# A change to a kernel

A Trainium2 kernel in Tile. Each change is traced through the code before it is run; then its result is given, and at the end why.

## The kernel

This version passes the check below.

~~~python
from contextlib import ExitStack
import concourse.bass as bass
import concourse.tile as tile
from concourse import mybir
from concourse.bass import ds, ts
from concourse.masks import make_identity, make_upper_triangular
from concourse._compat import with_exitstack
F32 = mybir.dt.float32
I32 = mybir.dt.int32
U32 = mybir.dt.uint32
AF = mybir.ActivationFunctionType
ALU = mybir.AluOpType
AX = mybir.AxisListType
P = 128
HEADS = 16
HD = 16
LN_EPS = 1e-5
DEN_EPS = 1e-6
@with_exitstack
def kernel_body(
    ctx: ExitStack,
    tc: tile.TileContext,
    x: bass.AP,
    wq: bass.AP,
    wk: bass.AP,
    wv: bass.AP,
    wo: bass.AP,
    bq: bass.AP,
    bk: bass.AP,
    bv: bass.AP,
    bo: bass.AP,
    rw: bass.AP,
    w1: bass.AP,
    b1: bass.AP,
    w2: bass.AP,
    b2: bass.AP,
    out: bass.AP,
):
    nc = tc.nc
    B, S, D = x.shape
    E, _, F = w1.shape
    TB = 512
    NT = TB // P
    NCC = D // P
    NFC = F // P
    NB = S // TB
    NG = 4
    HH = HEADS // 2
    W = 32
    ST = 256
    NS = ST // P
    ROUND_ENDS = (3, 4, 6, 8, 10, 12, 14, NB * B)
    ROUNDS = []
    for n in ROUND_ENDS:
        upto = max(0, -(-(2 * n * TB - E * (ST - 1)) // ST))
        if n == NB * B:
            upto = (2 * n * TB + E * (ST - 1)) // ST
        ROUNDS.append(upto - sum(ROUNDS))
    CAP = NB * B * TB + ST
    SPARE = E * CAP
    T = NB * B * TB
    R = D + 4
    const = ctx.enter_context(tc.tile_pool(name="const", bufs=1))
    wpool = ctx.enter_context(tc.tile_pool(name="weights", bufs=1))
    att = ctx.enter_context(tc.tile_pool(name="att", bufs=1))
    grp = ctx.enter_context(tc.tile_pool(name="grp", bufs=2))
    moe = ctx.enter_context(tc.tile_pool(name="moe", bufs=2))
    small = ctx.enter_context(tc.tile_pool(name="small", bufs=2))
    dram = ctx.enter_context(tc.tile_pool(name="dram", bufs=1, space=bass.MemoryType.DRAM))
    psum = ctx.enter_context(tc.tile_pool(name="psum", bufs=7, space=bass.MemoryType.PSUM))
    ps_s = ctx.enter_context(tc.tile_pool(name="ps_s", bufs=1, space=bass.MemoryType.PSUM))
    in_order = ctx.enter_context(ExitStack())
    in_order.enter_context(tc.manual_schedule(engines={mybir.EngineType.SP}))
    def bank(shape, name):
        return psum.tile(shape, F32, tag="ps", name=name)
    blocks = [(b, i * TB) for b in range(B) for i in range(NB)]
    def load_x(n: int):
        b, s0 = blocks[n]
        xt = att.tile([P, NT, D], F32, tag="x", bufs=4, name=f"x_{n}")
        step = P if n == 0 else TB
        for i in range(0, TB, step):
            (nc.sync if n == 0 and i // P % 2 == 0 else nc.scalar).dma_start(
                xt[:, i // P : (i + step) // P, :],
                x[b, s0 + i : s0 + i + step, :].rearrange("(t p) d -> p t d", p=P),
            )
        return xt
    xs = {0: load_x(0)}
    def load_square(w, name, queue, more=0):
        t = wpool.tile([P, NCC, D + more], F32, tag=name, name=name)
        queue.dma_start(t[:, :, 0:D], w.rearrange("(cc p) o -> p cc o", p=P))
        return t
    rw_sb = const.tile([P, NCC, E], F32, tag="rw", name="rw_sb")
    nc.scalar.dma_start(rw_sb, rw.rearrange("(cc p) e -> p cc e", p=P))
    wk_sb = load_square(wk, "wk_sb", nc.scalar)
    bk_sb = const.tile([P, NCC], F32, tag="bk", name="bk_sb")
    nc.sync.dma_start(bk_sb, bk)
    wq_sb = load_square(wq, "wq_sb", nc.sync)
    bq_sb = const.tile([P, NCC], F32, tag="bq", name="bq_sb")
    nc.sync.dma_start(bq_sb, bq)
    wv_sb = load_square(wv, "wv_sb", nc.sync, E)
    bv_bc = const.tile([P, D], F32, tag="bv", name="bv_bc")
    nc.sync.dma_start(bv_bc, bv.partition_broadcast(P))
    bo_bc = const.tile([P, D], F32, tag="bo", name="bo_bc")
    nc.sync.dma_start(bo_bc, bo.partition_broadcast(P))
    wo_sb = load_square(wo, "wo_sb", nc.sync, E)
    b1_sb = const.tile([P, E * NFC], F32, tag="b1", name="b1_sb")
    nc.sync.dma_start(b1_sb, b1)
    ident = const.tile([P, P], F32, tag="ident", name="ident")
    make_identity(nc, ident)
    neghalf = const.tile([P, NT], F32, tag="neghalf", name="neghalf")
    nc.vector.memset(neghalf, -0.5)
    def ins_of(i):
        return getattr(i, "ins", i)
    BEHIND = mybir.DependencyInfo(
        mybir.DependencyClass.NoSync, mybir.DependencyReason.SCHED_ONLY
    )
    def follow(inst, other):
        tc.add_manual_dep(
            ins_of(inst), ins_of(other).name, BEHIND, reason="order of issue"
        )
    QUIET = ROUND_ENDS[0] + 2
    def layernorm(src, dst, root_of=None, power=False, behind=None, first=False, last=None):
        st = small.tile([P, NT, 6], F32, tag="st", name="st")
        mv = small.tile([P, NT, 2], F32, tag="mv", name="mv")
        for t in range(NT):
            i = nc.vector.bn_stats(st[:, t, :], src[:, t, :])
            if behind:
                follow(i, behind[0])
            nc.vector.bn_aggr(mv[:, t, :], st[:, t, :])
        rstd = small.tile([P, NT], F32, tag="rstd", name="rstd")
        i = nc.vector.tensor_scalar_add(rstd, mv[:, :, 1], LN_EPS)
        if last is not None:
            follow(i, last)
        if power:
            root = small.tile([P, NT], F32, tag="root", name="root")
            nc.gpsimd.tensor_tensor(root, rstd, neghalf, ALU.pow)
        else:
            half = small.tile([P, NT], I32, tag="half", name="half")
            nc.vector.tensor_single_scalar(
                half, rstd.bitcast(I32), 1, op=ALU.logical_shift_right
            )
            guess = small.tile([P, NT], I32, tag="guess", name="guess")
            nc.vector.tensor_scalar(guess, half, -1.0, float(0x5F3759DF), ALU.mult, ALU.add)
            root = guess.bitcast(F32)
            error = small.tile([P, NT], F32, tag="error", name="error")
            for _ in range(3):
                nc.vector.scalar_tensor_tensor(error, root, -0.5, root, ALU.mult, ALU.mult)
                nc.vector.tensor_tensor(error, error, rstd, ALU.mult)
                nc.vector.scalar_tensor_tensor(root, error, 1.5, root, ALU.add, ALU.mult)
        if root_of is not None:
            nc.vector.tensor_tensor(root_of, rstd, root, ALU.mult)
        rstd = root
        shift = small.tile([P, NT], F32, tag="shift", name="shift")
        i = nc.vector.scalar_tensor_tensor(
            shift, mv[:, :, 0], -1.0, rstd, ALU.mult, ALU.mult
        )
        if behind is not None:
            behind[:] = [i]
        for t in range(NT):
            if t % 2 and not first:
                nc.scalar.activation(
                    dst[:, t, :], src[:, t, :], AF.Identity,
                    bias=shift[:, t : t + 1], scale=rstd[:, t : t + 1],
                )
                continue
            nc.vector.tensor_scalar(
                dst[:, t, :], src[:, t, :], mv[:, t, 0:1], rstd[:, t : t + 1],
                ALU.subtract, ALU.mult,
            )
        return rstd
    entered = {}
    turn = []
    def enter(n: int):
        xt = xs.pop(n)
        xn = att.tile([P, NT, D], F32, tag="xn", bufs=2, name=f"xn_{n}")
        std = small.tile([P, NT], F32, tag="std", bufs=3, name=f"std_{n}")
        layernorm(xt, xn, std, n <= QUIET, turn if n <= QUIET else None, n == 0)
        nc.gpsimd.tensor_tensor(
            xt, xt, bo_bc.unsqueeze(1).to_broadcast([P, NT, D]), ALU.add
        )
        entered[n] = xt, xn, std
    enter(0)
    causal = const.tile([P, P], F32, tag="causal", name="causal")
    make_upper_triangular(nc, causal)
    ones = const.tile([P, P], F32, tag="ones", name="ones")
    nc.vector.memset(ones, 1.0)
    before = const.tile([P, P], F32, tag="before", name="before")
    nc.vector.tensor_tensor(before, causal, ident, ALU.subtract)
    own = const.tile([P, HH, HD], F32, tag="own", name="own")
    nc.gpsimd.memset(own, 1.0)
    nc.gpsimd.affine_select(
        out=own, in_=own, compare_op=ALU.is_ge, fill=0.0, base=0,
        pattern=[[-HD, HH], [0, HD]], channel_multiplier=1,
    )
    nc.gpsimd.affine_select(
        out=own, in_=own, compare_op=ALU.is_ge, fill=0.0, base=HD - 1,
        pattern=[[HD, HH], [0, HD]], channel_multiplier=-1,
    )
    heads = const.tile([P, NCC, W], F32, tag="heads", name="heads")
    nc.vector.memset(heads, 0.0)
    for m in range(NCC):
        nc.vector.tensor_copy(heads[:, m, m * HH : (m + 1) * HH], own[:, :, 0])
    spread = const.tile([P, NCC, HH, HD], F32, tag="spread", name="spread")
    nc.gpsimd.memset(spread, 0.0)
    for t in range(NT):
        nc.gpsimd.affine_select(
            out=spread, in_=spread, compare_op=ALU.not_equal, fill=1.0, base=-W * t,
            pattern=[[-HH, NCC], [-1, HH], [0, HD]], channel_multiplier=1,
        )
    parity = const.tile([P, 2], F32, tag="parity", name="parity")
    for par in range(2):
        nc.vector.tensor_reduce(parity[:, par : par + 1], own[:, par::2, 0], AX.X, ALU.add)
    prio = const.tile([P, E], F32, tag="prio", name="prio")
    for e in range(E):
        nc.vector.memset(prio[:, e : e + 1], float(E - e))
    NK = max(max(ROUNDS), CAP // ST + 1) + 1
    count = const.tile([P, NK], F32, tag="count", name="count")
    nc.gpsimd.iota(
        count, pattern=[[1, NK]], base=0, channel_multiplier=0,
        allow_small_or_imprecise_dtypes=True,
    )
    vpads = []
    for i in range(2):
        vp = const.tile([P, NT, HH, 2 * W], F32, tag=f"vpad{i}", name=f"vpad_{i}")
        nc.gpsimd.memset(vp, 0.0)
        vpads.append(vp)
    state_ps = ps_s.tile([P, NCC, 2, HD], F32, tag="state", name="state_ps")
    rows = dram.tile([SPARE + CAP, R], F32, tag="rows", name="rows")
    out_rows = out.rearrange("b s d -> (b s) d")
    none = const.tile([P, NS, R], F32, tag="none", name="none")
    nc.gpsimd.memset(none, 0.0)
    nc.gpsimd.memset(none[:, :, D : D + 1], float(T))
    token = const.tile([P, NT], F32, tag="token", name="token")
    nc.gpsimd.iota(
        token, pattern=[[P, NT]], base=0, channel_multiplier=1,
        allow_small_or_imprecise_dtypes=True,
    )
    writes = []
    stored = []
    added = [[]]
    AFTER = mybir.DependencyInfo(mybir.DependencyClass.Sync, mybir.DependencyReason.DATA)
    def apart(inst, key):
        tc.declare_no_dep(inst, group=key, reason="disjoint rows")
        tc.add_to_no_dep_group(key, inst)
    def after(inst, others):
        for o in others:
            tc.add_manual_dep(inst, o.name, AFTER, reason="rows written before")
    cleared = []
    def clear_rows():
        first = rows.rearrange("(e c) d -> e c d", c=CAP)[:, 0:ST, :]
        i = ins_of(nc.sync.dma_start(
            first.rearrange("e (p a) d -> p e (a d)", a=NS),
            none.rearrange("p a d -> p (a d)").unsqueeze(1).to_broadcast([P, E + 1, NS * R]),
        ))
        apart(i, "none")
        cleared.append(i)
    def transposed(src, dst, name):
        for cc in range(NCC):
            pt = bank([P, NT, P], f"pt_{name}")
            for t in range(NT):
                nc.tensor.transpose(pt[:, t, :], src[:, t, ts(cc, P)], ident)
            nc.scalar.copy(dst[:, cc, :], pt.rearrange("p t i -> p (t i)"))
    def elu1(ps, bias, dst):
        ex = att.tile([P, TB], F32, tag="ex", bufs=2, name="ex")
        nc.scalar.activation(ex, ps, AF.Exp, bias=bias)
        nc.scalar.activation(dst, ps, AF.Relu, bias=bias)
        nc.vector.scalar_tensor_tensor(dst, ex, 1.0, dst, ALU.min, ALU.add)
    made = {}
    divided = [None]
    zlast = [None]
    def centre_router():
        ps = bank([P, E], "ps_mean")
        for cc in range(NCC):
            nc.tensor.matmul(
                ps, ones, rw_sb[:, cc, :], start=(cc == 0), stop=(cc == NCC - 1)
            )
        for cc in range(NCC):
            nc.vector.scalar_tensor_tensor(
                wv_sb[:, cc, D : D + E], ps, -1.0 / D, rw_sb[:, cc, :], ALU.mult, ALU.add
            )
    borw = const.tile([P, E], F32, tag="borw", name="borw")
    def apply_router():
        for src, name in ((wo_sb, "wo"), (bo_bc.unsqueeze(1), "bo")):
            N = NCC if name == "wo" else 1
            pt = bank([P, NCC, N, P], f"pt_{name}")
            for oc in range(NCC):
                for c in range(N):
                    nc.tensor.transpose(pt[:, oc, c, :], src[:, c, ts(oc, P)], ident)
            turn = att.tile([P, NCC, N, P], F32, tag="ex", bufs=2, name=f"turned_{name}")
            nc.scalar.copy(turn, pt)
            po = bank([P, N, E], f"po_{name}")
            for c in range(N):
                for oc in range(NCC):
                    nc.tensor.matmul(
                        po[:, c, :], turn[:, oc, c, :], wv_sb[:, oc, D : D + E],
                        start=(oc == 0), stop=(oc == NCC - 1),
                    )
            dst = wo_sb[:, :, D : D + E] if name == "wo" else borw.unsqueeze(1)
            nc.vector.tensor_copy(dst, po)
    def stage_a(n: int):
        b, s0 = blocks[n]
        if n not in entered:
            enter(n)
            yield
        xt, xn, std = entered.pop(n)
        if n + 1 < len(blocks):
            xs[n + 1] = load_x(n + 1)
        xnT = att.tile([P, NCC, TB], F32, tag="xnT", name=f"xnT_{n}")
        transposed(xn, xnT, "xn")
        if n == 0:
            centre_router()
        yield
        qT = att.tile([P, NCC, TB], F32, tag="qT", name=f"qT_{n}")
        kT = att.tile([P, NCC, TB], F32, tag="kT", bufs=2, name=f"kT_{n}")
        for w, bias, dst in ((wk_sb, bk_sb, kT), (wq_sb, bq_sb, qT)):
            for m in range(NCC):
                pp = bank([P, TB], "pp")
                for cc in range(NCC):
                    nc.tensor.matmul(
                        pp, w[:, cc, ts(m, P)], xnT[:, cc, :],
                        start=(cc == 0), stop=(cc == NCC - 1),
                    )
                elu1(pp, bias[:, m : m + 1], dst[:, m, :])
            yield
        z = att.tile([P, NCC, TB], F32, tag="z", name=f"z_{n}")
        carry = small.tile([P, NCC], F32, tag="carry", name=f"carry_{n}")
        for m in range(NCC):
            nc.vector.tensor_tensor_scan(
                z[:, m, :], kT[:, m, :], kT[:, m, :],
                0.0 if s0 == 0 else zlast[0][:, m : m + 1], ALU.add, ALU.bypass,
            )
        nc.vector.tensor_copy(carry, z[:, :, TB - 1])
        zlast[0] = carry
        i = nc.vector.tensor_tensor(z, z, qT, ALU.mult)
        if n > 0:
            turn[:] = [i]
        vp = vpads[n % 2]
        vp_v = vp.rearrange("p t q (s d) -> p t q s d", s=4)[:, :, :, 0::3, :]
        share = small.tile([P, NT, E], F32, tag="share", bufs=3, name=f"share_{n}")
        for t in range(NT):
            pv = bank([P, D + E], "pv")
            for cc in range(NCC):
                nc.tensor.matmul(
                    pv, xnT[:, cc, ts(t, P)], wv_sb[:, cc, :],
                    start=(cc == 0), stop=(cc == NCC - 1),
                )
            nc.vector.tensor_tensor(
                vp_v[:, t],
                pv[:, 0:D].rearrange("p (q s d) -> p q s d", s=2, d=HD),
                bv_bc.rearrange("p (q s d) -> p q s d", s=2, d=HD),
                ALU.add,
            )
            nc.scalar.activation(
                share[:, t, :], pv[:, D : D + E], AF.Copy, scale=std[:, t : t + 1]
            )
        yield
        k_tok = att.tile([P, NT, D], F32, tag="k_tok", bufs=2, name=f"k_tok_{n}")
        for t2 in range(NT // 2):
            pk = bank([P, 2, D], "pk")
            for j in range(2):
                for m in range(NCC):
                    nc.tensor.transpose(
                        pk[:, j, ts(m, P)], kT[:, m, ts(2 * t2 + j, P)], ident
                    )
            nc.scalar.copy(k_tok[:, 2 * t2 : 2 * t2 + 2, :], pk)
        if n < QUIET:
            enter(n + 1)
        yield
        pd = bank([P, P], "pd")
        for m in range(NCC):
            for t in range(NT):
                nc.tensor.matmul(
                    pd[W * t : W * t + W, :], heads[:, m, :], z[:, m, ts(t, P)],
                    start=(m == 0), stop=(m == NCC - 1), skip_group_check=True,
                    tile_position=(0, W * t),
                )
        rden = small.tile([P, P], F32, tag="rden", name="rden")
        nc.vector.tensor_scalar_add(rden, pd, DEN_EPS)
        nc.vector.reciprocal(rden, rden)
        yield
        yield
        qs = att.tile([P, NCC, TB], F32, tag="qs", bufs=2, name=f"qs_{n}")
        prs = [bank([P, NCC, P], f"pr_{t}") for t in range(NT)]
        for m in range(NCC):
            for t in range(NT):
                part = slice(W * t, W * t + W)
                nc.tensor.matmul(
                    prs[t][:, m, :], spread[part, m], rden[part, :], start=True, stop=True,
                    tile_position=(W * t, 0),
                )
        for t in range(NT):
            divided[0] = nc.vector.tensor_tensor(
                qs[:, :, ts(t, P)], qT[:, :, ts(t, P)], prs[t], ALU.mult
            )
        made[n] = (xt, kT, qs, k_tok, vp, vp_v, share)
        yield
    summed = {}
    sstate = [None]
    def stage_b(n: int):
        b, s0 = blocks[n]
        xt, kT, qs, k_tok, vp, vp_v, share = made.pop(n)
        vT = att.tile([P, NCC, TB], F32, tag="vT", bufs=2, name=f"vT_{n}")
        if s0 == 0:
            st = small.tile([P, NCC, NG, 2 * HD], F32, tag="S", bufs=2, name=f"S_{n}")
            nc.vector.memset(st, 0.0)
            sstate[0] = st
        def scores(c):
            qM = att.tile([P, NCC, 2, P], F32, tag="qM", bufs=2, name="qM")
            for par in range(2):
                nc.scalar.activation(
                    qM[:, :, par, :], qs[:, :, ts(c, P)], AF.Copy,
                    scale=parity[:, par : par + 1],
                )
            at = att.tile([P, NG, NCC, 2, P], F32, tag="at", bufs=2, name="at")
            sc = [bank([P, NCC, 2, P], f"sc_{g}") for g in range(NG)]
            for m in range(NCC):
                for g in range(NG):
                    part = slice(W * g, W * g + W)
                    nc.tensor.matmul(
                        sc[g][:, m, :, :], kT[part, m, ts(c, P)], qM[part, m, :, :],
                        start=True, stop=True,
                    )
            for g in range(NG):
                nc.vector.tensor_tensor(
                    at[:, g].rearrange("p m r i -> p (m r) i"),
                    sc[g].rearrange("p m r i -> p (m r) i"),
                    causal.unsqueeze(1).to_broadcast([P, NCC * 2, P]),
                    ALU.mult,
                )
            return at
        yield
        at = scores(0)
        yield
        for c in range(NT):
            nxt = scores(c + 1) if c + 1 < NT else None
            yield
            st = sstate[0]
            pn = bank([P, NCC, P], "pn")
            for m in range(NCC):
                nc.tensor.matmul(
                    pn[:, m, :], st[:, m].rearrange("p g d -> p (g d)"), qs[:, m, ts(c, P)],
                    start=(m == 0), stop=False, skip_group_check=True,
                )
            for m in range(NCC):
                for par in range(2):
                    for g in range(NG):
                        nc.tensor.matmul(
                            pn[W * g : W * g + W, m, :],
                            vp[:, c, NG * m + g, W * par : W * par + W],
                            at[:, g, m, par, :],
                            start=False, stop=(par == 1), skip_group_check=True,
                            tile_position=(0, W * g),
                        )
            nc.scalar.copy(vT[:, :, ts(c, P)], pn)
            if s0 + (c + 1) * P < S:
                for m in range(NCC):
                    for g in range(NG):
                        nc.tensor.matmul(
                            state_ps[W * g : W * g + W, m],
                            k_tok[:, c, P * m + W * g : P * m + W * g + W],
                            vp_v[:, c, NG * m + g],
                            start=(s0 == 0 and c == 0 and m == 0), stop=True,
                            skip_group_check=True, tile_position=(0, W * g),
                        )
                st = small.tile(
                    [P, NCC, NG, 2 * HD], F32, tag="S", bufs=2, name=f"S_{n}_{c}"
                )
                nc.vector.tensor_tensor(
                    st,
                    state_ps.rearrange("p m r d -> p m (r d)").unsqueeze(2).to_broadcast(
                        [P, NCC, NG, 2 * HD]
                    ),
                    own.rearrange("p (g r) d -> p g (r d)", r=2).unsqueeze(1).to_broadcast(
                        [P, NCC, NG, 2 * HD]
                    ),
                    ALU.mult,
                )
                sstate[0] = st
            at = nxt
            yield
        summed[n] = (xt, vT, share)
    bases = const.tile([P, E], F32, tag="base", name="bases")
    nc.vector.tensor_scalar_mul(bases, count[:, 0:E], float(CAP))
    ends = const.tile([P, E, 2 * NT + 1], F32, tag="ends", name="ends")
    nc.vector.tensor_copy(ends[:, :, 0], bases)
    taken = const.tile([P, E], F32, tag="taken", name="taken")
    nc.vector.memset(taken, 0.0)
    keepone = const.tile([P, E, 2 * NT + 1], F32, tag="keepone", name="keepone")
    nc.vector.memset(keepone, 1.0)
    nc.vector.memset(keepone[:, :, 0:1], 0.0)
    def stage_c(n: int):
        b, s0 = blocks[n]
        xt, vT, lg = summed.pop(n)
        if n == 0:
            apply_router()
        x1 = xt
        nc.vector.tensor_tensor(
            lg, lg, borw.unsqueeze(1).to_broadcast([P, NT, E]), ALU.add
        )
        for t in range(NT):
            px = bank([P, D + E], "px")
            for cc in range(NCC):
                nc.tensor.matmul(
                    px, vT[:, cc, ts(t, P)], wo_sb[:, cc, :],
                    start=(cc == 0), stop=(cc == NCC - 1),
                )
            nc.vector.tensor_tensor(x1[:, t, :], px[:, 0:D], xt[:, t, :], ALU.add)
            nc.vector.tensor_tensor(lg[:, t, :], px[:, D : D + E], lg[:, t, :], ALU.add)
        i = ins_of(nc.scalar.dma_start(
            out[b, s0 : s0 + TB, :].rearrange("(t p) d -> p t d", p=P), x1
        ))
        apart(i, "out")
        stored.append(i)
        yield
        sel = small.tile([P, NT, 2, E], F32, tag="sel", name="sel")
        def wide(v):
            return v.unsqueeze(2).to_broadcast([P, NT, E])
        prio_b = prio.unsqueeze(1).to_broadcast([P, NT, E])
        tops = []
        for r in range(2):
            top = small.tile([P, NT], F32, tag=f"top{r}", name="top")
            nc.vector.tensor_reduce(top, lg, AX.X, ALU.max)
            eq = small.tile([P, NT, E], F32, tag=f"eq{r}", name="eq")
            nc.vector.tensor_tensor(eq, lg, wide(top), ALU.is_equal)
            nc.vector.tensor_tensor(eq, eq, prio_b, ALU.mult)
            first = small.tile([P, NT], F32, tag=f"first{r}", name="first")
            nc.vector.tensor_reduce(first, eq, AX.X, ALU.max)
            selected = nc.vector.tensor_tensor(
                sel[:, :, r, :], eq, wide(first), ALU.is_equal
            )
            if r == 0:
                nc.vector.scalar_tensor_tensor(
                    lg, sel[:, :, 0, :], -3.0e38, lg, ALU.mult, ALU.add
                )
            tops.append(top)
        yield
        xn2 = att.tile([P, NT, R], F32, tag="xn2", bufs=3, name=f"xn2_{n}")
        rstd = layernorm(
            x1, xn2[:, :, 0:D], last=selected if n == len(blocks) - 1 else None
        )
        ed = small.tile([P, NT], F32, tag="ed", name="ed")
        nc.vector.tensor_tensor(ed, tops[0], tops[1], ALU.subtract)
        nc.vector.tensor_tensor(ed, ed, rstd, ALU.mult)
        nc.scalar.activation(xn2[:, :, D + 2], ed, AF.Tanh, scale=0.5)
        nc.vector.tensor_scalar(
            xn2[:, :, D + 1], xn2[:, :, D + 2], -0.5, 0.5, ALU.mult, ALU.add
        )
        nc.vector.tensor_scalar_add(xn2[:, :, D], token, float(n * TB))
        chosen = small.tile([P, NT, E], F32, tag="chosen", name="chosen")
        nc.vector.tensor_tensor(
            chosen, sel[:, :, 0, :],
            count[:, 0:E].unsqueeze(1).to_broadcast([P, NT, E]), ALU.mult,
        )
        nc.vector.tensor_reduce(xn2[:, :, D + 3], chosen, AX.X, ALU.add)
        yield
        sel_f = sel.rearrange("p t k e -> p (t k e)")
        M = 2 * NT
        pc = bank([P, 2, M, E], "pc")
        i = nc.tensor.matmul(
            pc[:, 0].rearrange("p m e -> p (m e)"), before, sel_f, start=True, stop=True
        )
        if n == len(blocks) - 1:
            follow(i, multiplied[0])
        nc.tensor.matmul(
            pc[:, 1].rearrange("p m e -> p (m e)"), ones, sel_f, start=True, stop=True
        )
        nc.vector.tensor_copy(
            ends[:, :, 1 : M + 1].rearrange("p e m -> p m e"), pc[:, 1]
        )
        upto = small.tile([P, E, M + 1], F32, tag="upto", name="upto")
        nc.vector.tensor_tensor_scan(
            upto.rearrange("p e m -> p (e m)"), keepone.rearrange("p e m -> p (e m)"),
            ends.rearrange("p e m -> p (e m)"), 0.0, ALU.mult, ALU.add,
        )
        at_slot = small.tile([P, M, E], F32, tag="at_slot", name="at_slot")
        nc.vector.tensor_tensor(
            at_slot, pc[:, 0], upto[:, :, 0:M].rearrange("p e m -> p m e"), ALU.add
        )
        nc.vector.tensor_tensor(
            at_slot, at_slot, sel.rearrange("p t k e -> p (t k) e"), ALU.mult
        )
        slot_f = small.tile([P, M], F32, tag="slot_f", name="slot_f")
        nc.vector.tensor_reduce(slot_f, at_slot, AX.X, ALU.add)
        slots = small.tile([P, M], U32, tag="slots", name="slots")
        nc.vector.tensor_copy(slots, slot_f)
        nc.vector.tensor_copy(ends[:, :, 0], upto[:, :, M])
        for k in range(2):
            for t in range(NT):
                s = ins_of(nc.gpsimd.indirect_dma_start(
                    out=rows[:, :],
                    out_offset=bass.IndirectOffsetOnAxis(
                        ap=slots[:, 2 * t + k : 2 * t + k + 1], axis=0
                    ),
                    in_=xn2[:, t, :], in_offset=None,
                ))
                apart(s, "rows")
                after(s, cleared)
                writes.append(s)
        yield
    holding = []
    def plan(r: int):
        N = ROUNDS[r]
        last = r == len(ROUNDS) - 1
        num = small.tile([P, E], F32, tag="num", name="num")
        i = nc.vector.tensor_tensor(num, ends[:, :, 0], bases, ALU.subtract)
        if not last:
            follow(i, divided[0])
        J = CAP // ST
        steps = small.tile([P, J], F32, tag="steps", name="steps")
        nc.vector.tensor_scalar(
            steps, count[:, 0:J], float(ST), 0.0 if last else float(ST - 1), ALU.mult, ALU.add
        )
        more = small.tile([P, E, J], F32, tag="more", bufs=1, name="more")
        nc.vector.tensor_tensor(
            more, num.unsqueeze(2).to_broadcast([P, E, J]),
            steps.unsqueeze(1).to_broadcast([P, E, J]), ALU.is_gt,
        )
        have = small.tile([P, E], F32, tag="have", name="have")
        nc.vector.tensor_reduce(have, more, AX.X, ALU.add)
        nc.vector.tensor_tensor(have, have, taken, ALU.subtract)
        cum = small.tile([P, E], F32, tag="cum", name="cum")
        nc.vector.tensor_tensor_scan(cum, have, have, 0.0, ALU.add, ALU.bypass)
        take = small.tile([P, E], F32, tag="take", name="take")
        nc.vector.tensor_tensor(take, have, cum, ALU.subtract)
        nc.vector.tensor_scalar(take, take, float(N), 0.0, ALU.add, ALU.max)
        nc.vector.tensor_tensor(take, take, have, ALU.min)
        nc.vector.tensor_tensor_scan(cum, take, take, 0.0, ALU.add, ALU.bypass)
        row0 = small.tile([P, E], F32, tag="row0", name="row0")
        nc.vector.tensor_tensor(row0, take, cum, ALU.subtract)
        nc.vector.tensor_tensor(row0, row0, taken, ALU.add)
        nc.vector.scalar_tensor_tensor(row0, row0, float(ST), bases, ALU.mult, ALU.add)
        nc.vector.tensor_tensor(taken, taken, take, ALU.add)
        cnt = count[:, 0:N]
        hot = small.tile([P, N, E], F32, tag="hot", bufs=1, name="hot")
        nc.vector.tensor_tensor(
            hot, cum.unsqueeze(1).to_broadcast([P, N, E]),
            cnt.unsqueeze(2).to_broadcast([P, N, E]), ALU.is_le,
        )
        te = grp.tile([P, N], F32, tag="te", name=f"te_{r}")
        nc.vector.tensor_reduce(te, hot, AX.X, ALU.add)
        nc.vector.tensor_scalar_min(te, te, float(E - 1))
        nc.vector.tensor_tensor(
            hot, te.unsqueeze(2).to_broadcast([P, N, E]),
            count[:, 0:E].unsqueeze(1).to_broadcast([P, N, E]), ALU.is_equal,
        )
        prod = small.tile([P, N, E], F32, tag="prod", bufs=1, name="prod")
        nc.vector.tensor_tensor(
            prod, hot, row0.unsqueeze(1).to_broadcast([P, N, E]), ALU.mult
        )
        off = small.tile([P, N], F32, tag="off", name="off")
        nc.vector.tensor_reduce(off, prod, AX.X, ALU.add)
        nc.vector.scalar_tensor_tensor(off, cnt, float(ST), off, ALU.mult, ALU.add)
        behind = None
        if last:
            nc.vector.tensor_scalar(num, num, -float(ST), 0.0, ALU.add, ALU.max)
            nc.vector.tensor_tensor(num, num, bases, ALU.add)
            nc.vector.tensor_tensor(
                prod, hot, num.unsqueeze(1).to_broadcast([P, N, E]), ALU.mult
            )
            final = small.tile([P, N], F32, tag="final", bufs=1, name="final")
            nc.vector.tensor_reduce(final, prod, AX.X, ALU.add)
            nc.vector.tensor_tensor(final, off, final, ALU.min)
            behind = grp.tile([P, N], F32, tag="behind", bufs=1, name="behind")
            nc.vector.tensor_tensor(behind, off, final, ALU.subtract)
            off = final
            full = small.tile([P, N], F32, tag="full", name="full")
            nc.vector.tensor_tensor(
                full, cum[:, E - 1 : E].to_broadcast([P, N]), cnt, ALU.is_gt
            )
            nc.vector.scalar_tensor_tensor(off, off, -float(SPARE), full, ALU.add, ALU.mult)
            nc.vector.tensor_scalar_add(off, off, float(SPARE))
        where = grp.tile([P, 2, N], I32, tag="where", name=f"where_{r}")
        nc.vector.tensor_copy(where[:, 0, :], te)
        nc.vector.tensor_copy(where[:, 1, :], off)
        b1t = grp.tile([P, N, NFC], F32, tag="b1t", name=f"b1t_{r}")
        b1_v = b1_sb.rearrange("p (e f) -> p f e", f=NFC)
        for f in range(NFC):
            nc.vector.tensor_tensor(
                prod, hot, b1_v[:, f, :].unsqueeze(1).to_broadcast([P, N, E]), ALU.mult
            )
            nc.vector.tensor_reduce(b1t[:, :, f], prod, AX.X, ALU.add)
        if last:
            held = grp.tile([P, 1], I32, tag="held", bufs=1, name="held")
            nc.vector.tensor_copy(held, cum[:, E - 1 : E])
            holding.append(held)
        return where, te, b1t, behind
    plans = {}
    multiplied = [None]
    def slot_tiles(todo):
        state = {}
        def fetch_rows(j):
            r, k = todo[j]
            if r not in plans:
                plans[r] = plan(r)
            where, te, b1t, behind = plans[r]
            e = nc.sync.value_load(where[0:1, 0, k : k + 1], min_val=0, max_val=E - 1)
            row = nc.sync.value_load(
                where[0:1, 1, k : k + 1], min_val=0, max_val=SPARE
            )
            xs_t = moe.tile([P, NS, R], F32, tag="xs", bufs=3, name=f"xs_{r}_{k}")
            i = ins_of(nc.sync.dma_start(
                xs_t, rows[ds(row, ST), :].rearrange("(a p) d -> p a d", p=P)
            ))
            tc.add_to_no_dep_group("rows", i)
            after(i, writes[: 2 * NT * ROUND_ENDS[r]] + cleared)
            state[j] = {
                "e": e, "xs": xs_t, "bias": b1t[:, k, :], "te": te[:, k : k + 1],
                "behind": None if behind is None else behind[:, k : k + 1],
            }
        def fetch_in(j):
            w1t = moe.tile([P, NCC, F], F32, tag="w1", bufs=3, name=f"w1_{j}")
            nc.sync.dma_start(
                w1t, w1[ds(state[j]["e"], 1), :, :].rearrange("o (cc p) f -> p (o cc) f", p=P)
            )
            state[j]["w1"] = w1t
        def fetch_out(j):
            e = state[j]["e"]
            w2t = moe.tile([P, NFC, D], F32, tag="w2", bufs=3, name=f"w2_{j}")
            nc.sync.dma_start(
                w2t, w2[ds(e, 1), :, :].rearrange("o (fc p) d -> p (o fc) d", p=P)
            )
            b2t = moe.tile([P, D], F32, tag="b2", bufs=3, name=f"b2_{j}")
            nc.sync.dma_start(b2t, b2[ds(e, 1), :].to_broadcast([P, D]))
            state[j]["w2"], state[j]["b2"] = w2t, b2t
        def turned(j):
            xs_t = state[j]["xs"]
            xT = moe.tile([P, NCC, ST], F32, tag="xT", name="xT")
            pt = bank([P, NCC, NS, P], "pt_xs")
            for cc in range(NCC):
                for a in range(NS):
                    nc.tensor.transpose(pt[:, cc, a, :], xs_t[:, a, ts(cc, P)], ident)
            copied = nc.vector.tensor_copy(
                xT.rearrange("p c s -> p (c s)"), pt.rearrange("p c a s -> p (c a s)")
            )
            state[j]["xs"] = xT
            to = moe.tile([P, NS], U32, tag="to", bufs=10, name=f"to_{j}")
            follow(nc.vector.tensor_copy(to, xs_t[:, :, D]), copied)
            wt = moe.tile([P, NS], F32, tag="wt", bufs=6, name=f"wt_{j}")
            follow(nc.vector.scalar_tensor_tensor(
                wt, xs_t[:, :, D + 3], state[j]["te"], xs_t[:, :, D + 2],
                ALU.is_equal, ALU.mult,
            ), copied)
            nc.vector.tensor_tensor(wt, wt, xs_t[:, :, D + 1], ALU.add)
            if state[j]["behind"] is not None:
                nc.vector.scalar_tensor_tensor(
                    wt, token[:, 0:NS], state[j]["behind"], wt, ALU.is_ge, ALU.mult
                )
            state[j]["to"], state[j]["wt"] = to, wt
        def hidden(j):
            xT, w1t, bias = (state[j][key] for key in ("xs", "w1", "bias"))
            hT = moe.tile([P, NFC, ST], F32, tag="hT", name="hT")
            for f2 in range(NFC // 2):
                ph = bank([P, 2, ST], "ph")
                for i in range(2):
                    f = 2 * f2 + i
                    for cc in range(NCC):
                        multiplied[0] = nc.tensor.matmul(
                            ph[:, i, :], w1t[:, cc, ts(f, P)], xT[:, cc, :],
                            start=(cc == 0), stop=(cc == NCC - 1),
                        )
                for i in range(2):
                    f = 2 * f2 + i
                    nc.scalar.activation(
                        hT[:, f, :], ph[:, i, :], AF.Gelu, bias=bias[:, f : f + 1]
                    )
            state[j]["hT"] = hT
        def output(j, behind_rows):
            mine = state.pop(j)
            w2t, b2t, hT, to, wt = (mine[key] for key in ("w2", "b2", "hT", "to", "wt"))
            py = bank([P, NS, D], "py")
            for a in range(NS):
                for f in range(NFC):
                    multiplied[0] = nc.tensor.matmul(
                        py[:, a, :], hT[:, f, ts(a, P)], w2t[:, f, :],
                        start=(f == 0), stop=(f == NFC - 1),
                    )
            yt = moe.tile([P, NS, D], F32, tag="y", bufs=4, name=f"y_{j}")
            nc.vector.tensor_tensor(
                yt, py, b2t.unsqueeze(1).to_broadcast([P, NS, D]), ALU.add
            )
            for a in range(NS):
                nc.vector.tensor_scalar_mul(yt[:, a, :], yt[:, a, :], wt[:, a : a + 1])
            def store():
                mine = []
                finished = len(writes) == 2 * NT * len(blocks) and behind_rows
                for a in range(NS):
                    i = ins_of(nc.gpsimd.indirect_dma_start(
                        out=out_rows, in_=yt[:, a, :], in_offset=None, compute_op=ALU.add,
                        bounds_check=T - 1, oob_is_err=False,
                        out_offset=bass.IndirectOffsetOnAxis(ap=to[:, a : a + 1], axis=0),
                    ))
                    if finished:
                        tc.add_manual_dep(i, writes[-1].name, BEHIND, reason="order of issue")
                    apart(i, f"out{len(added)}")
                    tc.add_to_no_dep_group("out", i)
                    after(i, added[-1] + stored)
                    mine.append(i)
                added.append(mine)
            return store
        J = len(todo)
        LEAD = 3
        for j in range(min(LEAD, J)):
            fetch_rows(j)
            if j < LEAD - 1:
                fetch_in(j)
        fetch_out(0)
        yield
        turned(0)
        if J > 1:
            yield
        wait = []
        for j in range(J + 1):
            if j < J:
                hidden(j)
            if j + 1 < J:
                turned(j + 1)
            if j + LEAD - 1 < J:
                fetch_in(j + LEAD - 1)
            if j < J:
                yield
            if j > 0:
                wait.append(output(j - 1, len(writes) == 2 * NT * len(blocks)))
            while len(wait) > (j < J):
                wait.pop(0)()
            if j + 1 < J:
                fetch_out(j + 1)
            if j + LEAD < J:
                fetch_rows(j + LEAD)
            if j < J:
                yield
    begins = {n - 1: r for r, n in enumerate(ROUND_ENDS)}
    HOLD = 2
    class Work:
        def __init__(self, todo):
            self.todo = todo
            self.it = slot_tiles(todo)
            self.steps = 0
        def step(self, n=1):
            for _ in range(n):
                if next(self.it, "end") == "end":
                    return False
                self.steps += 1
            return True
    LIKELY = 2 * NB * B * TB // ST + E // 2
    todo = [(r, k) for r, c in enumerate(ROUNDS) for k in range(c)]
    work = Work(todo[:LIKELY])
    open_tiles = 0
    NBLK = len(blocks)
    clear_rows()
    for s in range(NBLK + 2):
        gens = []
        if s < NBLK:
            gens.append(stage_a(s))
        if 0 <= s - 1 < NBLK:
            gens.append(stage_b(s - 1))
        if s - 2 >= 0:
            gens.append(stage_c(s - 2))
        limit = 2 * (open_tiles - 3)
        left = max(0, limit - work.steps)
        upto = min([n + 2 for n in begins if n + 2 >= s])
        if s == NBLK + 1:
            left = max(0, left - 2 * HOLD)
        share = -(-left // (upto - s + 1))
        ran = 0
        order = (22, 13, 5)[(s > NBLK - 1) + (s > NBLK)]
        i = 0
        while gens:
            for it in list(gens):
                if next(it, "end") == "end":
                    gens.remove(it)
                i += 1
                if s == NBLK + 1 and i == 2:
                    work.step()
                while s <= NBLK and ran < share and ran * order < i * share:
                    work.step()
                    ran += 1
        while ran < share:
            work.step()
            ran += 1
        if s - 2 in begins:
            open_tiles += ROUNDS[begins[s - 2]]
    while work.step():
        pass
    held = nc.values_load(holding[0][0:1, 0:1], min_val=0, max_val=ROUNDS[-1])
    in_order.close()
    with ExitStack() as within:
        for tile_ in todo[LIKELY:]:
            within.enter_context(tc.If(held > tile_[1]))
            for _ in slot_tiles([tile_]):
                pass
_OUTS = [((4, 2048, 256), 'float32')]
def kernel(**inputs):
    import numpy as _np
    import concourse.bacc as _bacc
    import concourse.tile as _tile
    from concourse import mybir as _mybir
    from concourse.bass_utils import run_bass_kernel_spmd as _run
    g = {k: _np.asarray(v) for k, v in inputs.items()}
    host = {
        'x': g['L0_attn_x'],
        'wq': g['L0_attn_Wq'],
        'wk': g['L0_attn_Wk'],
        'wv': g['L0_attn_Wv'],
        'wo': g['L0_attn_Wo'],
        'bq': g['L0_attn_bq'].reshape(-1, 128).T,
        'bk': g['L0_attn_bk'].reshape(-1, 128).T,
        'bv': g['L0_attn_bv'],
        'bo': g['L0_attn_bo'],
        'rw': g['L0_ffn_router_w'].T,
        'w1': g['L0_ffn_w1'].transpose(0, 2, 1),
        'b1': g['L0_ffn_b1'].reshape(-1, 128).T,
        'w2': g['L0_ffn_w2'].transpose(0, 2, 1),
        'b2': g['L0_ffn_b2'],
    }
    nc = _bacc.Bacc("TRN2", target_bir_lowering=False, num_devices=1)
    arrays, args = {}, []
    for name, a in host.items():
        a = _np.ascontiguousarray(a)
        arrays[f"in_{name}_dram"] = a
        args.append(nc.dram_tensor(f"in_{name}_dram", a.shape, _mybir.dt.from_np(a.dtype), kind="ExternalInput").ap())
    for i, (shape, dtype) in enumerate(_OUTS):
        dt = _mybir.dt.from_np(_np.dtype(dtype))
        args.append(nc.dram_tensor(f"out_{i}_dram", shape, dt, kind="ExternalOutput").ap())
    with _tile.TileContext(nc) as tc:
        kernel_body(tc, *args)
    r = _run(nc, [arrays], core_ids=[0])
    got = tuple(r.results[0][f"out_{i}_dram"] for i in range(len(_OUTS)))
    return got[0]
~~~

## The check

Each version is built for the chip and then run in the instruction-level simulator with its race detector on. The run must end, and the outputs must be finite and agree with the reference within bounds. A version can fail by a data race, a semaphore race, a deadlock, NaN or inf, wrong values, a read of memory that it has not written, or a refusal by the build. The simulator fills memory that was never written with NaN and refuses most reads of bytes that still belong to an earlier tile. Tile gives a tile its slot at its first write; tiles of one tag take their slots in the order in which the code first writes them, while other ready work may be reordered; a deadlock over slots is found when the kernel is built.

## Change 1, to the kernel above

~~~diff
--- before.py
+++ after.py
@@ -594,6 +594,7 @@
                     in_=xn2[:, t, :], in_offset=None,
                 ))
                 apart(s, "rows")
+                tc.add_to_no_dep_group(f"rows{n}", s)
                 after(s, cleared)
                 writes.append(s)
         yield
@@ -702,6 +703,8 @@
                 xs_t, rows[ds(row, ST), :].rearrange("(a p) d -> p a d", p=P)
             ))
             tc.add_to_no_dep_group("rows", i)
+            for later in range(ROUND_ENDS[r], NB * B):
+                tc.declare_no_dep(i, group=f"rows{later}", reason="rows not yet counted")
             after(i, writes[: 2 * NT * ROUND_ENDS[r]] + cleared)
             state[j] = {
                 "e": e, "xs": xs_t, "bias": b1t[:, k, :], "te": te[:, k : k + 1],
~~~

### Trace

1. Hunk 1 (`stage_c`): each of the 8 scatters of block n into the DRAM tile `rows` also joins the group `rows{n}`. Hunk 2 (`fetch_rows`): the SP load of `rows[ds(row, ST), :]` into `xs_t` declares no dependency on `rows{later}` for `later` from `ROUND_ENDS[r]` to 15. No buffer, bank, tag or shape changes.

2. Names and operands. `n` is the parameter of `stage_c`, and `NB * B` is 16. For the last round `range(16, 16)` is empty, so nothing is dropped there. A group such as `rows9` may have no members yet when it is named. The builder's handling of that is not printed; `declare_no_dep` already precedes any member in `apart`, so an empty group is accepted there.

3. What ordered load against scatter before? The load joins `rows` but does not declare itself free of it. A later scatter therefore ignores the load, while the load still waits for every scatter already traced. The explicit list `writes[: 2 * NT * ROUND_ENDS[r]]` covers only 8 scatters per counted block. After the change that list is all that remains against blocks at or past `ROUND_ENDS[r]`.

4. Is a load of round r confined to rows of blocks below `ROUND_ENDS[r]`? Its `row` comes from `plan(r)`, which reads `ends[:, :, 0]` as it stands when the plan is traced. `stage_c(n)` advances `ends` in its fourth segment. The claim holds only if `plan(r)` is traced before the segment of block `ROUND_ENDS[r]`.

5. Round counts. E is not printed; take E = 8. For n = 3, (3072 - 2040)/256 rounds up to 5. For n = 4, 2056/256 rounds up to 9, so round 1 has 4 tiles. Tiles 0..4 are round 0 and tile 5 opens round 1. In `slot_tiles`, step 1 fetches tiles 0..2, and tile m ≥ 3 is fetched in step 2m - 2. Tile 5 is thus fetched in step 8.

6. s = 5: `open_tiles` = 5, limit 4, share 4, order 22. The first step comes at i = 1. `stage_c(3)` reaches its fourth segment at i = 12. `plan(0)` sees blocks 0..2, matching `ROUND_ENDS[0]` = 3. Tile 4, loaded in the next s, uses the same plan and reads only full tiles of those blocks. Round 0 closes clean.

7. s = 6: `open_tiles` = 9, limit 12, left 8, upto 7, share 4. Steps 5, 6, 7, 8 fire at i = 1, 6, 12, 17 (from `ran * 22 < i * 4`). The three generators are visited in turn, so `stage_c(4)` gets i = 3, 6, 9, 12. At i = 12 it writes `ends` and issues block 4's scatters. Step 8 then calls `plan(1)` at i = 17, when `ends` covers blocks 0..4 while `ROUND_ENDS[1]` is 4.

8. Can such a tile contain block 4's rows? After 5 blocks an expert holds about 640 rows, hence two full tiles. Round 0 took about one tile from each of experts 0..4, and round 1 takes the second tile (rows 256..511) of the early experts. After 4 blocks each expert holds about 512 rows, some fewer, so the top of such a tile is written by block 4's scatters for typical inputs.

9. Does anything else order them? The SP load waits through `value_load` on VectorE's `where`. VectorE work proves that `slots` was computed, not that the Pool scatter landed. The Trainium skill's DMA page says DMAs are ordered by a completion semaphore, not by a shared queue or engine. `follow(i, divided[0])` is a `NoSync` edge on VectorE. `xs` slot reuse waits on readers of older tiles. `after` stops at `writes[:32]`, while block 4 holds `writes[32:40]`, and hunk 2 removed `rows4`. No remaining line holds the load.

10. Does the result depend on E? With E = 4, round 1 begins at tile 9, fetched in step 16, again at i = 17 of s = 6. With E = 16, round 0 is empty and `plan(1)` is first traced at s = 8, with `ends` covering blocks 0..5 and waits on 4 only. The mismatch survives.

11. Slots and space are unaffected, and removing edges adds no cycle. Stale or unwritten DRAM could also be read as NaN, but only if timing lets the load win; the missing order exists on any timing. The forecast is an unordered scatter write and load of the same bytes of `rows`, first at round 1's tiles.

Verdict before the run: it fails with a data race (chance of passing: 10 in 100).

### Result

The version failed with a data race.

~~~text
RaceCondition: Single-core race (core 0)
READ(rows_189) without proper synchronization with prior op WRITE(rows_189) that updates DMASW2_49 to 80, but this READ only waited on DMASW2_49 >= 64. Both are SDMA packets (numbered per (queue, engine) ring, over the whole run, in the order their producers registered them): prior is packet #34 on SWDGE queue 0 (qPoolDynamic) engine 1; current is packets on HWDGE queue of SP (qSPDynamicHW) engines 0,1,2,3,4,5,6,7,8,9,10,11,12,13,14,15 (#33 on engine 0): different DMA queues, and nothing but a waited semaphore orders packets across queues. Remedy: wait the earlier DMA's semaphore before issuin [cut]
Prior Instruction I-3009 :  PL DMACopy wait:S[DVE_49]>=711 out=[dt.float32@rows_189_set:[[260, 76032], [1, 260]]] in=[dt.float32@xn2_4_2907_set:[[1040, 128], [1, 260]], dt.uint32@slots_3004_set:[[8, 128], [1, 1]], R[Pool_last_index_3007]] queue=qPoolDynamic mode=Copy oob_is_err=True cce_op=AluOpType.bypass single_packet=False ant_dge_precooked=False  update:S[DMASW2_49]+=16
Current Instruction I-3529 :  SP DMACopy wait:S[DMAHW2_49]>=96 out=[dt.float32@xs_1_1_3528_set:[[520, 128], [260, 2], [1, 260]], R64[SP_bcreg0_lo:SP_bcreg0_hi]] in=[dt.float32@rows_189_set:R[SP_tmp_15978][[260, 128], [33280, 2], [1, 260]], R64[SP_bcreg0_lo:SP_bcreg0_hi]] queue=qSPDynamicHW mode=Copy oob_is_err=True cce_op=AluOpType.bypass single_packet=False ant_dge_precooked=True  update:S[DMAHW2_49]+=16
~~~

## Trying a fix

Step 7 of the trace found it: `xn2_4` is block 4, whose scatter brings its counter to 80, while the `xs_1_1` load of round 1 waited only for 64. The repair must cut at the blocks that `plan(1)` counted, 5, instead of `ROUND_ENDS[1]`, 4; other rounds need the same.

~~~diff
--- before.py
+++ after.py
@@ -693,6 +693,6 @@
             r, k = todo[j]
             if r not in plans:
-                plans[r] = plan(r)
-            where, te, b1t, behind = plans[r]
+                plans[r] = plan(r), len(writes) // (2 * NT)
+            (where, te, b1t, behind), counted = plans[r]
             e = nc.sync.value_load(where[0:1, 0, k : k + 1], min_val=0, max_val=E - 1)
             row = nc.sync.value_load(
@@ -704,7 +704,7 @@
             ))
             tc.add_to_no_dep_group("rows", i)
-            for later in range(ROUND_ENDS[r], NB * B):
+            for later in range(counted, NB * B):
                 tc.declare_no_dep(i, group=f"rows{later}", reason="rows not yet counted")
-            after(i, writes[: 2 * NT * ROUND_ENDS[r]] + cleared)
+            after(i, writes[: 2 * NT * counted] + cleared)
             state[j] = {
                 "e": e, "xs": xs_t, "bias": b1t[:, k, :], "te": te[:, k : k + 1],
~~~

`stage_c` updates `ends` and appends its 8 writes within one segment, so `len(writes)` at plan time names exactly the counted blocks. Rounds before the last take only full tiles, all below those `ends`; later scatters write other rows. Every added wait is for a scatter already traced, and no tile or slot changes. The remaining risk is a semaphore race: scatters that the load now ignores may increment counters it waits on. Loads in the passing version already stood so against later scatters. Chance of passing: 84 in 100.

The patched version passed the check.

The run confirms that the check finds no fault once the cut is `counted`; the patched version was not run on a chip. This cures the fault. Round 1 gives up only its independence from block 4, which was unsafe. The words "other rounds need the same" were wrong: with E = 8, every other plan is traced when exactly `ROUND_ENDS[r]` blocks are counted. `plan(2)`, for one, is made in step 16 at i = 9 of s = 8, before the fourth segment of `stage_c(6)`, so the patch moves the cut of round 1 alone. Loads traced after further blocks keep theirs: tile 7, fetched in step 12, stays free of block 5. The new `range` bound and the longer `writes` slice were not tested apart, so neither is proven necessary.

## Why change 1 failed

A declared independence holds only for blocks that the plan behind the load has not counted. The stated reason "rows not yet counted" is false for a block whose segment of `stage_c` was traced before the plan, because `plan` reads `ends` as it then stands, whatever `ROUND_ENDS` says.

In the kernel before the change, the load's automatic dependency on every scatter already traced protected these lines.

On hardware the load could read stale rows: the Trainium skill's DMA page says that only a completion semaphore orders a DMA after another whose bytes it reads.

The trace in hindsight. Step 7 decided it, and its count holds: 66 < 68 at i = 17. Tile 6, `xs_1_1`, follows in step 10 at i = 6 of s = 7, before block 5's scatters, which agrees with block 4 being the writer named.

Step 5 took E = 8 because E was not printed; the message's 76032 rows are 9 × 8448 and confirm it. Step 8's overlap rested on typical routing; the message names a block 4 scatter against round 1's second tile, which supports it. Why `xs_1_1` rather than `xs_1_0` is reported stays open.

The patched version supports step 4's condition: with the cut taken from the blocks traced when the plan is made, the check passes.

To carry over. When a declared independence rests on which blocks a plan has counted, run the trace order to see how far the counter had advanced when the plan was made, and compare that with the list of writes the load still waits for.
